# A change to a kernel

A Trainium2 kernel in raw Bass. Each change is traced through the code before it is run; then its result is given, and at the end why.

## The inputs

The reference program's inputs, by name, type and shape:

~~~text
x: float32 [16, 256, 512]
ctx_1024: float32 [16, 256, 512]
mask_Bx1x1xS2_if1: int32 [16, 1, 1, 256]
mask_BxS2_bk0: bool [16, 256]
L0_xattn_Wv: float32 [512, 512]
L0_xattn_bv: float32 [512]
L0_xattn_Wk: float32 [512, 512]
L0_xattn_bk: float32 [512]
L0_xattn_Wq: float32 [512, 512]
L0_xattn_bq: float32 [512]
L0_xattn_Wo: float32 [512, 512]
L0_xattn_bo: float32 [512]
L0_ffn_w_gate: float32 [2048, 512]
L0_ffn_w_up: float32 [2048, 512]
L0_ffn_w_down: float32 [512, 2048]
L1_xattn_ln_g: float32 [512]
L1_xattn_ln_b: float32 [512]
L1_xattn_Wq: float32 [512, 512]
L1_xattn_Wkv: float32 [512, 1024]
L1_xattn_Wo: float32 [512, 512]
L1_ffn_w_gate: float32 [8, 512]
L1_ffn_w1: float32 [8, 512, 256]
L1_ffn_w2: float32 [8, 256, 512]
L1_ffn_w3: float32 [8, 512, 256]
L1_ffn_sw1: float32 [512, 512]
L1_ffn_sw2: float32 [512, 512]
L1_ffn_sw3: float32 [512, 512]
L1_ffn_expert_bias: float32 [8]
~~~

## The kernel

This version passes the check below. Parts that the changes do not touch are left out, as marked.

~~~python
import concourse.bass as bass
from concourse import mybir
from contextlib import ExitStack
F32 = mybir.dt.float32
F32R = mybir.dt.float32r
BF16 = mybir.dt.bfloat16
U32 = mybir.dt.uint32
ALU = mybir.AluOpType
ACT = mybir.ActivationFunctionType
AX = mybir.AxisListType
P = 128
BATCH, SEQ, DIM = 16, 256, 512
# ... lines 13 to 30 left out
    def plus(self, k):
        return Element(self.index, self.par + k, self.count, self.group)
    def has(self, k):
        return not isinstance(self.n, int) or self.n + k < self.count
# ... lines 35 to 53 left out
def rows_of(t, el, tiles=QT):
# ... lines 55 to 70 left out
    def count(self, kinds, u, el):
        def upto(n):
            return sum(v[0] in kinds for v, _ in self.order[:self.place[u, n] + 1])
        if isinstance(el.n, int):
            return upto(el.n)
        each = sum(v[0] in kinds for v in self.iteration)
        return el.n * each + (upto(self.MIDDLE) - self.MIDDLE * each)
    def before_in_bank(self, u, el):
        n = el.n if isinstance(el.n, int) else self.MIDDLE
        for v, m in reversed(self.order[:self.place[u, n]]):
            if self.bank(v, Element(0, m, self.batches)) == self.bank(u, el):
                return v, el.plus(m - n)
        return None, None
def attention_phase(nc, tag, heads, x_in, ctx_in, mask_in, mask_value, x_out, w_views, q_bias, k_bias,
                    v_bias, out_bias, ln_gain, ln_bias, spent=(), batches=BATCH):
    hd = DIM // heads
    hpg = P // hd
    GROUPS = KC
    pairs = heads // 2
    QUADS = heads // 4
    S_SETS = 4 // hpg
    sm_scale = float(hd) ** -0.5
    normed_twice = ln_gain is not None
    with ExitStack() as ctx:
        def sb(name, shape, dt=F32):
            return ctx.enter_context(nc.sbuf_tensor(f"{tag}_{name}", shape, dt))
        sems = []
        def sem(name):
            sems.append(ctx.enter_context(nc.semaphore(f"{tag}_{name}")))
            return sems[-1]
        def bank(name):
            return ctx.enter_context(nc.psum_tensor(f"{tag}_{name}", [P, 512], F32))
        wq, wk, wv, wo = [sb(w, [P, 2, KC, DIM], F32R) for w in ("wq", "wk", "wv", "wo")]
        ident = sb("ident", [P, P])
        cols = sb("cols", [P, 6, KC])
        BQ, BK, BV, GAIN, LBIAS = range(5)
        bo_row = sb("bo_row", [P, DIM])
        neg_half = sb("neg_half", [P, QT])
        xbuf = sb("xbuf", [P, 2, QT, DIM])
        cbuf = sb("cbuf", [P, 2, QT, DIM])
        resb = sb("resb", [P, 2, QT, DIM])
        mraw = sb("mraw", [P, 2, SEQ], mask_in.dtype)
        mbias = sb("mbias", [P, 2, SEQ])
        xn = sb("xn", [P, QT, DIM])
        stats = sb("stats", [P, QT, 6])
        mv = sb("mv", [P, QT, 2])
        ln = sb("ln", [P, 6, QT])
        xnT = sb("xnT", [P, 2, KC, SEQ], F32R)
        cT = sb("cT", [P, 2, KC, SEQ], F32R)
        qT = sb("qT", [P, 2, 2, KC, SEQ], F32R)
        kT = sb("kT", [P, 2, 2, KC, SEQ], F32R)
        vb = sb("vb", [P, 2, QT, DIM])
        probs = sb("probs", [P, 4, 2, QT, SEQ])
        negm = sb("negm", [P, 4, 2, QT])
        ssum = sb("ssum", [P, 4, 2 * QT])
        rinv = sb("rinv", [P, 4, 2 * QT])
        pT = sb("pT", [P, 2, hpg, QT, SEQ])
        oT = sb("oT", [P, 2, 2, KC, SEQ], F32R)
        stage_q = probs[:, 2:4].rearrange("p s h t k -> p (s h t k)")
        stage_k = probs[:, 0:2].rearrange("p s h t k -> p (s h t k)")
        stage_v = vb[:].rearrange("p s t k -> p (s t k)")
        stage_o = pT[:].rearrange("p g h t k -> p (g h t k)")[:, 0:KC * DIM]
        view_q, view_k, view_v, view_o = w_views
        WEIGHTS = {"Wv": (0, view_v, stage_v, wv), "Wk": (1, view_k, stage_k, wk), "Wq": (2, view_q, stage_q, wq),
                   "Wo": (3, view_o, stage_o, wo)}
        s_bank = [bank(f"s{i}") for i in range(4)]
        x_bank = [bank("x0"), bank("x1")]
        pt_bank = bank("pt")
        o_bank = bank("o")
        w_loaded = [sem(f"w_loaded{i}") for i in range(4)]
        (cols_loaded, ident_zero, consts_ready, w_gained, w_hi, w_lo, qbias_mm, cols_ready,
         x_loaded0, x_loaded1, c_loaded0, c_loaded1, m_loaded0, m_loaded1, r_loaded0, r_loaded1,
         stored0, stored1, bn_done, stats_ready, ln_step, xn_ready, mbias_ready, res_ready,
         x_done, hi_done, lo_done, v_done, s_done, ttr_done, exp_done, recip_done, even_normed, odd_normed,
         pt_done, even_out, odd_out, pv_done, othi_done, otlo_done, out_done) = [sem(s) for s in (
             "cols_loaded ident_zero consts_ready w_gained w_hi w_lo qbias_mm cols_ready "
             "x_loaded0 x_loaded1 c_loaded0 c_loaded1 m_loaded0 m_loaded1 r_loaded0 r_loaded1 "
             "stored0 stored1 bn_done stats_ready ln_step xn_ready mbias_ready res_ready "
             "x_done hi_done lo_done v_done s_done ttr_done exp_done recip_done even_normed odd_normed "
             "pt_done even_out odd_out pv_done othi_done otlo_done out_done").split()]
# ... lines 151 to 157 stand in the diff
        else:
            SLOTS = [[["tc0", "tc1"], ["tx0", "tx1"], ["k0a", "k0b", "q0a", "q0b"], ["o0a", "o0b"]],
                     [["o1a", "o1b"], ["k1a", "k1b"], ["q1a", "q1b", "v0a"], ["v0b", "v1a", "v1b"]]]
        BEHIND = ("o0", "o1")
        def finished(parts):
            return [u.rstrip("b") for u in parts if u[-1] != "a"]
        UNITS = [u for quad in SLOTS for parts in quad for u in finished(parts)]
        ALL, SPLIT = "tvkqo", "tkq"
        PROLOGUE = ["Wv", "tc0", "tc1", "Wk", "v0", "v1", "tx0", "Wq", "tx1", "k0", "k1", "Wo", "q0", "q1"]
        PE_PROLOGUE = ["tc0", "tc1", "Wv", "v0", "v1", "tx0", "Wk", "tx1", "Wq", "k0", "k1", "q0", "q1", "Wo"]
        FIRST_UNITS = [u for u in PE_PROLOGUE if u not in WEIGHTS]
        units = UnitOrder(FIRST_UNITS, UNITS, BEHIND, batches)
        NCOLS = sum(b is not None for b in (q_bias, k_bias, v_bias, ln_gain, ln_bias, out_bias))
        def bank_of(el, u):
            return x_bank[units.bank(u, el)]
        def owner(el, u):
            return el.plus(units.offset(u))
        def exists(el, u):
            n = el.n
            return not isinstance(n, int) or 0 <= n + units.offset(u) < batches
        def has_before(el):
            return not isinstance(el.n, int) or el.n > 0
        def next_quad(el, q):
# ... lines 181 to 187 stand in the diff
            if back == 0:
                return el, 2 * q
            return (el, 2 * q - 1) if q > 0 else (el.plus(-1), GROUPS - 1)
        def feature_rows(u):
            bias = {"q": BQ, "k": BK}[u[0]]
            if (q_bias is None and not normed_twice) if u[0] == "q" else k_bias is None:
                bias = None
            return [2 * int(u[1]), 2 * int(u[1]) + 1], bias
        def slot_of(q, h):
            return 2 * (q % 2) + h // 2
        with nc.Block() as block:
            @block.sync
            def _(sp):
                def load_weight(name):
                    n, view, stage, _ = WEIGHTS[name]
                    sp.dma_start(stage.rearrange("p (k n) -> p k n", k=KC), view.rearrange("(k p) n -> p k n", p=P)) \
                      .then_inc(w_loaded[n], 16)
                def load_columns():
                    for n, b in enumerate((q_bias, k_bias, v_bias, ln_gain, ln_bias)):
                        if b is not None:
                            sp.dma_start(cols[:, n, :], b.rearrange("(k p) -> p k", p=P),
                                         allow_slow_non_contiguous=True).then_inc(cols_loaded, 16)
                    if out_bias is not None:
                        sp.dma_start(bo_row[:], out_bias.rearrange("(a n) -> a n", a=1).broadcast_to([P, DIM])) \
                          .then_inc(cols_loaded, 16)
                def load(el):
                    xs, cs = rows_of(x_in, el), rows_of(ctx_in, el)
                    ms = mask_in[bass.ds(el.n, 1), :].broadcast_to([P, SEQ])
                    wait_apart(sp, xn_ready, (el.n - 1) * QT)
                    sp.dma_start(xbuf[:, el.par], xs).then_inc(x_loaded[el.par], 16)
                    wait_apart(sp, x_done, units.count(ALL, "tc1", el.plus(-2)))
                    sp.dma_start(cbuf[:, el.par], cs).then_inc(c_loaded[el.par], 16)
                    wait_apart(sp, mbias_ready, el.n - 1)
                    sp.dma_start(mraw[:, el.par], ms).then_inc(m_loaded[el.par], 16)
                def load_first(dst, src, par, done):
                    sp.dma_start(dst[:, par], rows_of(src, Element(0, par, batches))).then_inc(done[par], 16)
                def store(el):
                    dst = rows_of(x_out, el)
                    wait_apart(sp, out_done, (el.n + 1) * QT)
                    sp.dma_start(dst, resb[:, el.par]).then_inc(stored[el.par], 16)
                load_first(cbuf, ctx_in, 0, c_loaded)
                load_weight("Wv")
                load_first(xbuf, x_in, 0, x_loaded)
                load_columns()
                load_weight("Wk")
                load_weight("Wq")
                load_first(xbuf, x_in, 1, x_loaded)
                load_first(cbuf, ctx_in, 1, c_loaded)
                for par in range(2):
                    sp.dma_start(mraw[:, par], mask_in[par:par + 1, :].broadcast_to([P, SEQ])).then_inc(m_loaded[par], 16)
                load_weight("Wo")
                load_first(resb, x_in, 0, r_loaded)
                def iteration(el):
                    if el.has(2):
                        load(el.plus(2))
                    nxt, prev = el.plus(1), el.plus(-1)
                    if has_before(el):
                        store(prev)
                    if el.has(1):
                        rs = rows_of(x_in, nxt)
                        if has_before(el):
                            wait_apart(sp, stored[prev.par], prev.dma())
                        sp.dma_start(resb[:, nxt.par], rs).then_inc(r_loaded[nxt.par], 16)
                run_elements(sp, batches, iteration)
                store(Element(0, batches - 1, batches))
                for par in range(2):
                    sp.wait_ge(stored[par], batches // 2 * 16)
            @block.gpsimd
            def _(pool):
                clear_semaphores(nc, spent)
                nc.gpsimd.memset(ident[:], 0.0).then_inc(ident_zero, 1)
                nc.gpsimd.memset(neg_half[:], -0.5).then_inc(consts_ready, 1)
                pool.wait_ge(ident_zero, 1)
                nc.gpsimd.affine_select(out=ident[:], in_=ident[:], compare_op=ALU.not_equal, fill=1.0, base=0,
                                        pattern=[[-1, P]], channel_multiplier=1).then_inc(consts_ready, 1)
                pool.wait_ge(consts_ready, 2)
                LN_STEPS = 9 if normed_twice else 4
                def normalise(el):
                    step = [0]
                    def chained(ins):
# ... lines 268 to 305 left out
                def iteration(el):
                    for q in range(QUADS):
                        ne, nq = next_quad(el, q)
                        for m in range(2) if nq > 0 or el.has(1) else ():
                            norm_probs(ne, nq, m)
                        if q == QUADS // 2 - 1 and el.has(2):
                            normalise(el.plus(2))
                        if q == QUADS - 1 and out_bias is not None:
                            add_out_bias(el)
                run_elements(pool, batches, iteration)
            @block.scalar
            def _(act):
                def hi_of_weight(name):
                    n, _, stage, w = WEIGHTS[name]
                    act.wait_ge(w_loaded[n], 16)
                    if name == "Wq" and normed_twice:
                        act.wait_ge(w_gained, KC)
                    nc.scalar.activation(w[:, HI].rearrange("p k n -> p (k n)"), stage, ACT.Copy).then_inc(w_hi, 1)
                    if name == "Wq" and normed_twice:
                        act.wait_ge(qbias_mm, 1)
                        nc.scalar.activation(cols[:, BQ], o_bank[:, 0:KC], ACT.Copy).then_inc(cols_ready, 1)
                        act.wait_ge(cols_ready, 1)
                    if name == "Wq":
                        act.wait_ge(cols_loaded, NCOLS * 16)
                def hi_of(el, u):
                    if u[0] == "o":
                        return
                    act.wait_ge(x_done, units.count(ALL, u, el))
                    src = bank_of(el, u)
                    t = int(u[-1])
                    if u[0] == "v":
                        nc.scalar.activation(vb[:, el.par, t], src[:], ACT.Copy).then_inc(v_done, 1)
                    elif u[0] == "t":
                        dst = {"c": cT, "x": xnT}[u[1]]
                        nc.scalar.activation(dst[:, HI, :, t * P:(t + 1) * P],
                                             src[:].rearrange("p (k n) -> p k n", k=KC), ACT.Copy) \
                            .then_inc(hi_done, 1)
                    else:
                        dst = {"q": qT, "k": kT}[u[0]]
                        fs, bias = feature_rows(u)
                        if bias is None:
                            nc.scalar.activation(dst[:, el.par, HI, fs[0]:fs[0] + 2].rearrange("p f n -> p (f n)"),
                                                 src[:], ACT.Copy).then_inc(hi_done, 1)
                        else:
                            for m, f in enumerate(fs):
                                last = nc.scalar.activation(dst[:, el.par, HI, f], src[:, m * SEQ:(m + 1) * SEQ],
                                                            ACT.Identity, bias=cols[:, bias, f:f + 1])
                            last.then_inc(hi_done, 1)
                def hi_of_slot(el, q, j):
                    for u in finished(SLOTS[q][j]):
                        if exists(el, u):
                            hi_of(owner(el, u), u)
                def exps(el, q, h):
                    s = slot_of(q, h)
                    for t in range(QT):
                        act.wait_ge(ttr_done, (el.n * heads + 4 * q + h) * QT + t + 1)
                        pr = probs[:, s, h % 2, t]
                        nc.scalar.activation(pr, pr, ACT.Exp, bias=negm[:, s, h % 2, t:t + 1], scale=-1.0,
                                             accum_out=ssum[:, s, QT * (h % 2) + t:QT * (h % 2) + t + 1]) \
                            .then_inc(exp_done, 1)
                def probs_out(el, q, j):
                    h = 4 * q + j
                    act.wait_ge(pt_done, el.n * heads + h + 1)
                    nc.scalar.activation(pT[:, (h // hpg) % 2, h % hpg].rearrange("p t n -> p (t n)"),
                                         pt_bank[:], ACT.Copy).then_inc(odd_out, 1)
                def attn_hi(el, g):
                    act.wait_ge(pv_done, el.n * GROUPS + g + 1)
                    if v_bias is None:
                        nc.scalar.activation(oT[:, el.par, HI, g], o_bank[:, 0:SEQ], ACT.Copy).then_inc(othi_done, 1)
                    else:
                        nc.scalar.activation(oT[:, el.par, HI, g], o_bank[:, 0:SEQ], ACT.Identity,
                                             bias=cols[:, BV, g:g + 1]).then_inc(othi_done, 1)
                def attn_hi_after(el, q, j):
                    if j in PV_AFTER:
                        ge, g = group_of(el, q, PV_AFTER[j])
                        if ge is el or has_before(el):
                            attn_hi(ge, g)
                for u in PROLOGUE:
                    if u in WEIGHTS:
                        hi_of_weight(u)
                    else:
                        hi_of(Element(0, 0, batches), u)
                for h in range(4):
                    exps(Element(0, 0, batches), 0, h)
                def iteration(el):
                    for q in range(QUADS):
                        ne, nq = next_quad(el, q)
# ... lines 393 to 401 stand in the diff
                        if more:
                            exps(ne, nq, 2)
                        attn_hi_after(el, q, 2)
                        if more:
                            exps(ne, nq, 3)
                        hi_of_slot(el, q, 2)
                        probs_out(el, q, 3)
                        hi_of_slot(el, q, 3)
                run_elements(act, batches, iteration)
                attn_hi(Element(0, batches - 1, batches), GROUPS - 1)
            @block.vector
            def _(dve):
                def lo_of_weight(name):
                    n, _, stage, w = WEIGHTS[name]
                    if name == "Wq" and normed_twice:
                        dve.wait_ge(w_loaded[n], 16)
                        dve.wait_ge(cols_loaded, NCOLS * 16)
                        dve.wait_ge(qbias_mm, 1)
                        for k in range(KC):
                            rows = stage[:, k * DIM:(k + 1) * DIM]
                            nc.vector.tensor_scalar(rows, rows, cols[:, GAIN, k:k + 1], None, ALU.mult) \
                                .then_inc(w_gained, 1)
                        dve.wait_ge(w_gained, KC)
                    dve.wait_ge(w_hi, n + 1)
                    nc.vector.tensor_tensor(w[:, LO].rearrange("p k n -> p (k n)"), stage,
                                            w[:, HI].rearrange("p k n -> p (k n)").bitcast(F32), ALU.subtract) \
                        .then_inc(w_lo, 1)
                    if name == "Wq" and normed_twice:
                        dve.wait_ge(cols_ready, 1)
                    if name == "Wq":
                        dve.wait_ge(cols_loaded, NCOLS * 16)
                def row_stats(el):
                    dve.wait_ge(x_loaded[el.par], el.dma())
                    wait_for(dve, xn_ready, el.n * QT)
                    for t in range(QT):
                        nc.vector.bn_stats(stats[:, t], xbuf[:, el.par, t]).then_inc(bn_done, 1)
                    wait_apart(dve, bn_done, (el.n + 1) * QT)
                    for t in range(QT):
                        last = nc.vector.bn_aggr(mv[:, t], stats[:, t])
                    last.then_inc(stats_ready, 1)
                def mask_bias(el):
                    dve.wait_ge(m_loaded[el.par], el.dma())
                    nc.vector.tensor_scalar(mbias[:, el.par], mraw[:, el.par], 0.0, mask_value,
                                            ALU.is_equal, ALU.mult).then_inc(mbias_ready, 1)
                def scores_out(el, q, h):
                    s = slot_of(q, h)
                    wait_apart(dve, s_done, (el.n * QUADS + q) * S_SETS + h * S_SETS // 4 + 1)
                    for t in range(QT):
                        nc.vector.tensor_tensor_reduce(
                            out=probs[:, s, h % 2, t], in0=s_bank[h][:, t * SEQ:(t + 1) * SEQ],
                            in1=mbias[:, el.par], scale=-sm_scale, scalar=BIG, op0=ALU.add, op1=ALU.min,
                            accum_out=negm[:, s, h % 2, t:t + 1]).then_inc(ttr_done, 1)
                def probs_out(el, q, j):
                    h = 4 * q + j
                    dve.wait_ge(pt_done, el.n * heads + h + 1)
                    nc.vector.tensor_copy(pT[:, (h // hpg) % 2, h % hpg].rearrange("p t n -> p (t n)"), pt_bank[:]) \
                        .then_inc(even_out, 1)
                def recip(el, q, m):
                    s, pair = slot_of(q, 2 * m), el.n * pairs + 2 * q + m
                    dve.wait_ge(exp_done, (pair + 1) * 2 * QT)
                    nc.vector.reciprocal(rinv[:, s], ssum[:, s]).then_inc(recip_done, 1)
                    dve.wait_ge(recip_done, pair + 1)
                    for t in range(QT):
                        pr = probs[:, s, 0, t]
                        last = nc.vector.tensor_scalar(pr, pr, rinv[:, s, t:t + 1], None, ALU.mult)
                    last.then_inc(even_normed, 1)
                def rows_out(el, t):
                    if out_bias is None:
                        dve.wait_ge(r_loaded[el.par], el.dma())
                    else:
                        dve.wait_ge(res_ready, (el.n + 1) * QT)
                    dve.wait_ge(x_done, units.count(ALL, f"o{t}", el))
                    nc.vector.tensor_tensor(resb[:, el.par, t], bank_of(el, f"o{t}")[:], resb[:, el.par, t], ALU.add) \
                        .then_inc(out_done, 1)
                def lo_of(el, u):
                    if u[0] == "v":
                        return
                    t = int(u[-1])
                    if u[0] == "o":
                        rows_out(el, t)
                        return
                    dve.wait_ge(hi_done, units.count(SPLIT, u, el))
                    src = bank_of(el, u)
                    if u[0] == "t":
                        dst = {"c": cT, "x": xnT}[u[1]]
                        cut = slice(t * P, (t + 1) * P)
                        nc.vector.tensor_tensor(dst[:, LO, :, cut], src[:].rearrange("p (k n) -> p k n", k=KC),
                                                dst[:, HI, :, cut].bitcast(F32), ALU.subtract).then_inc(lo_done, 1)
                        return
                    dst = {"q": qT, "k": kT}[u[0]]
                    fs, bias = feature_rows(u)
                    if bias is None:
                        hi, lo = (dst[:, el.par, part, fs[0]:fs[0] + 2].rearrange("p f n -> p (f n)")
                                  for part in (HI, LO))
                        nc.vector.tensor_tensor(lo, src[:], hi.bitcast(F32), ALU.subtract).then_inc(lo_done, 1)
                    else:
                        for m, f in enumerate(fs):
                            last = nc.vector.scalar_tensor_tensor(
                                dst[:, el.par, LO, f], src[:, m * SEQ:(m + 1) * SEQ], cols[:, bias, f:f + 1],
                                dst[:, el.par, HI, f].bitcast(F32), ALU.add, ALU.subtract)
                        last.then_inc(lo_done, 1)
                def lo_of_slot(el, q, j):
                    for u in finished(SLOTS[q][j]):
                        if exists(el, u):
                            lo_of(owner(el, u), u)
                def attn_lo(el, g):
                    dve.wait_ge(othi_done, el.n * GROUPS + g + 1)
                    if v_bias is None:
                        nc.vector.tensor_tensor(oT[:, el.par, LO, g], o_bank[:, 0:SEQ], oT[:, el.par, HI, g].bitcast(F32),
                                                ALU.subtract).then_inc(otlo_done, 1)
                    else:
                        nc.vector.scalar_tensor_tensor(oT[:, el.par, LO, g], o_bank[:, 0:SEQ], cols[:, BV, g:g + 1],
                                                       oT[:, el.par, HI, g].bitcast(F32), ALU.add, ALU.subtract) \
                            .then_inc(otlo_done, 1)
                def attn_lo_after(el, q, j):
                    if j in PV_AFTER:
                        ge, g = group_of(el, q, PV_AFTER[j])
                        if ge is el or has_before(el):
                            attn_lo(ge, g)
                row_stats(Element(0, 0, batches))
                for u in PROLOGUE:
                    if u in WEIGHTS:
                        lo_of_weight(u)
                    else:
                        lo_of(Element(0, 0, batches), u)
                mask_bias(Element(0, 0, batches))
                row_stats(Element(0, 1, batches))
                for h in range(4):
                    scores_out(Element(0, 0, batches), 0, h)
                for m in range(2):
                    recip(Element(0, 0, batches), 0, m)
                def iteration(el):
                    for q in range(QUADS):
# ... lines 535 to 549 stand in the diff
                        attn_lo_after(el, q, 1)
# ... lines 551 to 556 stand in the diff
                            recip(ne, nq, 0)
                        lo_of_slot(el, q, 2)
                        if more:
                            recip(ne, nq, 1)
                        if q == QUADS // 2 - 1 and el.has(2):
                            row_stats(el.plus(2))
                run_elements(dve, batches, iteration)
                last = Element(0, batches - 1, batches)
                lo_of_slot(last, QUADS - 1, 3)
                attn_lo(last, GROUPS - 1)
                for t in range(QT):
                    rows_out(last, t)
            @block.tensor
            def _(pe):
                pe.wait_ge(consts_ready, 2)
                def weight_ready(name):
                    n, _, stage, _ = WEIGHTS[name]
                    if name == "Wq" and normed_twice:
                        pe.wait_ge(w_loaded[n], 16)
                        pe.wait_ge(cols_loaded, NCOLS * 16)
                        for f in range(KC):
                            for k in range(KC):
                                last = nc.tensor.matmul(o_bank[:, f:f + 1], stage[:, k * DIM + f * P:k * DIM + (f + 1) * P],
                                                        cols[:, LBIAS, k:k + 1], start=(k == 0), stop=(k == KC - 1))
                        last.then_inc(qbias_mm, 1)
                        pe.wait_ge(cols_ready, 1)
                    pe.wait_ge(w_lo, n + 1)
                def bank_free(el, u):
                    v, ve = units.before_in_bank(u, el)
                    if v is None:
                        return
                    if v[0] == "v":
                        pe.wait_ge(v_done, units.count("v", v, ve))
                    elif v[0] == "o":
                        pe.wait_ge(out_done, units.count("o", v, ve))
                    else:
                        pe.wait_ge(lo_done, units.count(SPLIT, v, ve))
                def use(el, u):
                    part, u = (u[-1], u[:-1]) if u[-1] in "ab" else ("", u)
                    halves = {"a": range(KC // 2), "b": range(KC // 2, KC), "": range(KC)}[part]
                    if part != "b":
                        bank_free(el, u)
                    dst, t = bank_of(el, u), int(u[-1])
                    if u[0] == "t":
                        if u[1] == "x":
                            pe.wait_ge(xn_ready, el.n * QT + t + 1)
                            src = xn[:, t]
                        else:
                            pe.wait_ge(c_loaded[el.par], el.dma())
                            src = cbuf[:, el.par, t]
                        for k in range(KC):
                            last = nc.tensor.transpose(dst[:, k * P:(k + 1) * P], src[:, k * P:(k + 1) * P], ident[:])
                    elif u[0] in "vo":
                        if u[0] == "v":
                            pe.wait_ge(lo_done, units.count(SPLIT, f"tc{t}", el))
                        src, w = (cT, wv) if u[0] == "v" else (oT[:, el.par], wo)
                        for k in halves:
                            if u[0] == "o" and t == 0:
                                pe.wait_ge(otlo_done, el.n * GROUPS + k + 1)
                            for a, b in TERMS:
                                last = nc.tensor.matmul(dst[:], src[:, a, k, t * P:(t + 1) * P], w[:, b, k],
                                                        start=(k == 0 and (a, b) == TERMS[0]),
                                                        stop=(k == KC - 1 and (a, b) == TERMS[-1]))
                    else:
                        w, src, need = (wq, xnT, "tx1") if u[0] == "q" else (wk, cT, "tc1")
                        pe.wait_ge(lo_done, units.count(SPLIT, need, el))
                        for m, f in enumerate(feature_rows(u)[0]):
                            if part == "ab"[1 - m]:
                                continue
                            for k in range(KC):
                                for a, b in TERMS:
                                    last = nc.tensor.matmul(dst[:, m * SEQ:(m + 1) * SEQ],
                                                            w[:, b, k, f * P:(f + 1) * P], src[:, a, k],
                                                            start=(k == 0 and (a, b) == TERMS[0]),
                                                            stop=(k == KC - 1 and (a, b) == TERMS[-1]))
                    if part != "a":
                        last.then_inc(x_done, 1)
                def use_slot(el, q, j):
                    for u in SLOTS[q][j]:
                        name = u.rstrip("ab")
                        if exists(el, name):
                            use(owner(el, name), u)
                def scores(el, q):
                    pe.wait_ge(lo_done, units.count(SPLIT, quad_needs(q), el))
                    wait_for(pe, ttr_done, (el.n * QUADS + q) * 4 * QT)
# ... lines 642 to 682 left out
                def iteration(el):
                    for q in range(QUADS):
                        ne, nq = next_quad(el, q)
                        for j in range(4):
                            transpose_probs(el, q, j)
                            if j == 0 and (nq > 0 or el.has(1)):
                                scores(ne, nq)
                            if j in PV_AFTER:
                                ge, g = group_of(el, q, PV_AFTER[j])
# ... lines 692 to 708 left out
        def sb(name, shape, dt=F32):
# ... lines 710 to 1103 left out
        def sb(name, shape, dt=F32):
# ... lines 1105 to 1418 left out
                before = rsb("before", [P, EXPERTS, EXPERTS])
# ... lines 1420 to 1423 left out
                row = rsb("row", [P, tiles, 2])
# ... lines 1425 to 1682 left out
        return nc.dram_tensor(name, shape, F32, kind="Internal").ap()
# ... lines 1684 to 1710 left out
~~~

## The check

Each version is built for the chip and then run in the instruction-level simulator with its race detector on. The run must end, and the outputs must be finite and agree with the reference within bounds. A version can fail by a data race, a semaphore race, a deadlock, NaN or inf, wrong values, a read of memory that it has not written, or a refusal by the build. The simulator fills memory that was never written with NaN and refuses most reads of bytes that still belong to an earlier tile.

## Change 1, to the kernel above

~~~diff
--- before.py
+++ after.py
@@ -151,7 +151,7 @@
         x_loaded, c_loaded = (x_loaded0, x_loaded1), (c_loaded0, c_loaded1)
         m_loaded, r_loaded, stored = (m_loaded0, m_loaded1), (r_loaded0, r_loaded1), (stored0, stored1)
         if QUADS == 4:
-            SLOTS = [[["tc0"], [], ["o0a", "o0b"], ["tc1", "o1a"]],
+            SLOTS = [[["tc0"], ["o0a"], ["o0b", "tc1"], ["o1a"]],
                      [["o1b"], ["tx0", "v0a"], ["v0b", "tx1"], ["k0a"]],
                      [["k0b"], ["q0a"], ["q0b"], ["v1a"]],
                      [["v1b"], ["k1a", "k1b"], ["q1a"], ["q1b"]]]
@@ -181,7 +181,7 @@
             return (el, q + 1) if q + 1 < QUADS else (el.plus(1), 0)
         def quad_needs(q):
             return "q" + str(q // 2 if QUADS == 4 else q)
-        PV_AFTER = {1: -1} if QUADS == 4 else {1: -1, 2: 0}
+        PV_AFTER = {0: -1} if QUADS == 4 else {1: -1, 2: 0}
         def group_of(el, q, back):
             if hpg == 4:
                 return (el, q - 1) if q > 0 else (el.plus(-1), GROUPS - 1)
@@ -393,9 +393,10 @@
                         more = nq > 0 or el.has(1)
                         if more:
                             exps(ne, nq, 0)
+                        probs_out(el, q, 1)
+                        attn_hi_after(el, q, 0)
+                        attn_hi_after(el, q, 1)
                         hi_of_slot(el, q, 0)
-                        probs_out(el, q, 1)
-                        attn_hi_after(el, q, 1)
                         if more:
                             exps(ne, nq, 1)
                         hi_of_slot(el, q, 1)
@@ -535,15 +536,15 @@
                         ne, nq = next_quad(el, q)
                         more = nq > 0 or el.has(1)
                         probs_out(el, q, 0)
+                        if more:
+                            scores_out(ne, nq, 0)
                         if q > 0:
                             lo_of_slot(el, q - 1, 3)
                         elif has_before(el):
                             lo_of_slot(el.plus(-1), QUADS - 1, 3)
-                        if q == 0 and el.has(1):
-                            mask_bias(el.plus(1))
                         if more:
-                            scores_out(ne, nq, 0)
                             scores_out(ne, nq, 1)
+                        attn_lo_after(el, q, 0)
                         lo_of_slot(el, q, 0)
                         if more:
                             scores_out(ne, nq, 2)
@@ -551,6 +552,8 @@
                         if more:
                             scores_out(ne, nq, 3)
                         probs_out(el, q, 2)
+                        if q == QUADS // 2 - 1 and el.has(1):
+                            mask_bias(el.plus(1))
                         lo_of_slot(el, q, 1)
                         attn_lo_after(el, q, 2)
                         if more:
~~~

### Trace

1. Hunks in order.
   - `SLOTS` for `QUADS == 4`, quad 0: `o0a` moves to slot 1, `o0b` and `tc1` go to slot 2, `o1a` stays in slot 3. Touches the two x banks, `oT`, `cT`.
   - `PV_AFTER` for four quads: `{1: -1}` becomes `{0: -1}`. Touches `o_bank`, `pT`, `oT`, `pv_done`.
   - Scalar: `probs_out(el, q, 1)` and the `attn_hi_after` calls go ahead of `hi_of_slot(el, q, 0)`.
   - Vector: `scores_out(ne, nq, 0)` goes ahead of the slot 3 leftovers; `attn_lo_after(el, q, 0)` is added.
   - Vector: `mask_bias(el.plus(1))` moves to quad `QUADS // 2 - 1`, after `probs_out(el, q, 2)`.

2. Unit order. With four quads `finished` gives tc0, o0, tc1, o1, tx0, v0, tx1, k0, q0, v1, k1, q1, both before and after. `UNITS` is therefore unchanged, and so are bank choice, `units.count` and `before_in_bank`. Scalar and Vector walk the same table, so `hi_done` and `lo_done` still rise in unit order.

3. Is the split o0 safe in its bank? `o0a` runs k = 0, 1 with `start` at k = 0; `o0b` runs k = 2, 3. No other x unit lies between them, and transposes and scores use other banks. Each k waits `otlo_done >= el.n * GROUPS + k + 1`. Group 3 of the previous element is issued at quad 0, j = 0, and Vector's `attn_lo` follows `scores_out(ne, nq, 1)`, so slot 2 can receive its value. At element 0 `exists` is false for o units. No partial sum is lost.

4. Does PV at j = 0 find its probabilities? Group q-1 needs heads 4(q-1) to 4(q-1)+3. Head 3's copy is Scalar's `probs_out(el, q, 3)` at the end of the earlier quad. The bodies of the transpose and PV routines are left out. The copies it needs are all issued in the earlier quad, so no new wait can point forward. TensorE writes land in issue order according to the Trainium skill's PSUM page, so the later `pt_done` that lets `pT` be rewritten also follows this earlier PV.

5. Could `vb` or `oT` be overwritten? PV for (el-1, group 3) reads the `vb` parity that v0 of el+1 rewrites. v0 is issued in quad 1, and its Scalar copy waits on `x_done`, behind that PV. `attn_hi(el, 0)` in quad 1 writes the other `oT` parity from the one o1 reads. Both are closed.

6. Four-quad deadlock check. TensorE: transpose 0, scores, PV, slot 0, transpose 1. Scalar: exps 0, copy 1, `attn_hi`, slot 0. Transpose 1 needs Vector's copy 0, which is first in its quad. Slot 0 holds tc0, o1b, k0b or v1b; tc0's prior bank holder is k1, finished by the earlier quad's `lo_of_slot(el, q, 1)`. Vector reaches `attn_lo` after scores 0, the old slot 3 and scores 1, none needing Scalar's new later work. tc1 in slot 2 needs tc0's lo, which Vector does before scores 2. No cycle appears.

7. Two quads: `attn_hi_after(el, q, 1)` now precedes slot 0's hi. Does PV at j = 1 wait on that hi? Slot 0 is tc0, tc1 or o1. The former holders v0 and v1 were released by Scalar's previous slot 3; o1's holder q0 was released in slot 2. TensorE passes slot 0 to transpose 1 and PV without the new hi. Vector's `lo_of_slot(el, q, 0)` waits for Scalar, which needs only scores 0 by then. It holds.

8. Does early `scores_out(ne, nq, 0)` block on slot 3's leftovers? TensorE's `scores` waits for q0 or q1. With four quads, q1 in quad 3 slot 3 gets its lo in the next quad 0, where scores for quad 1 need only q0; quad 2's scores come at quad 1. With two quads, q1 finishes in slot 2. The `probs` slot being written was last read by quad nq-2's transposes, issued before `s_done`.

9. Is `mbias` ready? Four quads write it in quad 1 and first read it in quad 3; two quads write in quad 0 and read in quad 1. In between, `recip` issues and waits on its own `recip_done`, later on the same strict FIFO Vector queue. The old reader of that parity belongs to el-1. SP's load of n+2 wants `mbias_ready` n+1, already reached in iteration n-1, so `mraw` is not held up.

10. Tail. At element 15, quad 3, `more` is false, slots for element 16 do not exist, and the final `attn_hi` and `attn_lo` take group 3 once. No group is doubled: quads 0 to 3 take groups -1, 0, 1, 2.

11. No fault was found. The riskiest change is PV at j = 0 with its copies. It is closed by `act.wait_ge(pv_done, el.n * GROUPS + g + 1)`, `dve.wait_ge(othi_done, el.n * GROUPS + g + 1)`, and the earlier quad's copies. The hidden PV body leaves a small doubt. The forecast is a pass.

Verdict before the run: it passes the check (chance of passing: 88 in 100).

### Result

The version passed the check. It also gave the right result on a Trainium2 chip.

## Why change 1 passed

A near version failed with a data race:

~~~text
RaceCondition: Single-core race (core 0)
READ(a_mbias) without proper synchronization with prior op WRITE(a_mbias) which is DVE instruction #135, but this READ is only synchronized with DVE instructions through #131.
Prior Instruction I-1857 : DVE TensorScalarPtr wait:S[a_m_loaded1]>=16 out=[dt.float32@a_mbias_set+256:[[512, 128], [1, 256]]] in=[dt.int32@a_mraw_set+256:[[512, 128], [1, 256]], 0, -100000000000000000000] op0=AluOpType.is_equal reverse0=False op1=AluOpType.mult reverse1=False apply_transpose=False is_tensor_scalar_addr=False is_scalar_tensor_tensor=False is_tensor_tensor_scan=False negate_second_output=False  update:S[a_mbias_ready]++1
[cut]
~~~

From that version to this one:

~~~diff
--- before.py
+++ after.py
@@ -537,6 +537,4 @@
                         more = nq > 0 or el.has(1)
                         probs_out(el, q, 0)
-                        if q == QUADS - 1 and el.has(1):
-                            mask_bias(el.plus(1))
                         if more:
                             scores_out(ne, nq, 0)
@@ -555,4 +553,6 @@
                             scores_out(ne, nq, 3)
                         probs_out(el, q, 2)
+                        if q == QUADS // 2 - 1 and el.has(1):
+                            mask_bias(el.plus(1))
                         lo_of_slot(el, q, 1)
                         attn_lo_after(el, q, 2)
~~~

The riskiest move is `mask_bias(el.plus(1))`. It writes `mbias[:, el.par]`, and `scores_out` reads the same bytes as `in1=mbias[:, el.par]` on the same engine, first in quad `QUADS - 1`, where the next element's scores begin. `scores_out` itself waits only on `s_done`, a TensorE count that did not confirm the mask write in the near version.

The near version wrote the mask in that same quad, directly ahead of `scores_out(ne, nq, 0)`. Its message shows the write as DVE instruction #135, with the read synchronized only through #131. The printed write waits `S[a_m_loaded1]>=16`, so it is element 1's mask. The reader is likely the first `tensor_tensor_reduce` after it.

This version writes in quad `QUADS // 2 - 1`, after `probs_out(el, q, 2)`. `recip(ne, nq, 0)` follows in that quad, and `dve.wait_ge(recip_done, pair + 1)` waits for an increment made by a later Vector instruction. Vector's queue is strict FIFO in the Trainium skill's PSUM page, so that wait covers the mask write before the reading quad begins: quad 3 of four, or quad 1 of two. The page on VectorE adds that DRAIN does not make a same-engine read after write safe. The parent wrote in quad 0, which left the same `recip` waits in between.

The trace in hindsight. The forecast was right. Step 9 decided it: it found the `recip_done` wait between the mask write and its first read. Step 11 nevertheless named PV at j = 0 as the riskiest change.

Step 7 is false where it says Scalar "needs only scores 0 by then": ahead of slot 0 it now also waits `pt_done` in `probs_out(el, q, 1)` and `pv_done` in `attn_hi`. TensorE reaches both before it needs slot 0's new hi, so the conclusion stands.

Steps 4 and 6 rest partly on left-out lines, the PV body and the bank order. The pass settles those doubts for the versions that ran.

To carry over. When a same-engine write is moved nearer to its read in raw Bass, find between them an explicit drain or a wait on an increment made by that write or by a later instruction of that engine; a wait on another engine's count such as `s_done` did not suffice in the near version.
